# A change to a kernel

A Trainium2 kernel in raw Bass. Each change is traced through the code before it is run; then its result is given, and at the end why.

## The inputs

From the reference program:

~~~python
kernel_name = 'mk_hybrid_d1_jaxref_r8_e87bd2'
~~~

The reference program's inputs, by name, type and shape:

~~~text
L0_attn_a_hidden_state: float32 [1, 1024, 512]
L0_attn_a_wq: float32 [512, 512]
L0_attn_a_bq: float32 [512]
L0_attn_a_wk: float32 [512, 128]
L0_attn_a_bk: float32 [128]
L0_attn_a_wv: float32 [512, 128]
L0_attn_a_bv: float32 [128]
L0_attn_a_wo: float32 [512, 512]
L0_attn_a_bo: float32 [512]
L0_attn_b_scales_q: float32 [4, 4096]
L0_attn_b_scales_k: float32 [4, 1024]
L0_attn_b_scales_v: float32 [4, 1024]
L0_attn_b_scales_o: float32 [32, 512]
L0_attn_b_qw_q: int32 [512, 4096]
L0_attn_b_qw_k: int32 [512, 1024]
L0_attn_b_qw_v: int32 [512, 1024]
L0_attn_b_qw_o: int32 [4096, 512]
L0_ffn_W_base: float32 [512, 512]
L0_ffn_b_base: float32 [512]
L0_ffn_W_router: float32 [8, 512]
L0_ffn_A: float32 [8, 16, 512]
L0_ffn_B: float32 [8, 512, 16]
~~~

## The kernel

This version passes the check below. Parts that the changes do not touch are left out, as marked.

~~~python
from contextlib import ExitStack
import numpy as np
import concourse.bass as bass
from concourse import mybir
P = 128
S = 1024
D = 512
T = S // P
KC = D // P
HALF = S // 2
NH = 32
G = 8
R = NH // G
HD = D // NH
K_PART = (0, 0, 1, 0, 1, 2)
Q_PART = (0, 1, 0, 2, 1, 0)
STACK = HD * len(K_PART)
NEG = 3
KT = S // P
MM = R * (HALF // P) * 2
PTS = 4
VW = 32
BW = R * P + 2 * P
BH = R + 1
SC_B = float(P) ** -0.5
ZERO = 8.0
NE = 8
RANK = 16
# ... lines 29 to 36 stand in the diff
ALU = mybir.AluOpType
ACT = mybir.ActivationFunctionType
AX = mybir.AxisListType
ds = bass.ds
def build(nc, x_d, wq_d, bq_d, wk_d, bk_d, wv_d, bv_d, wo_d, bo_d,
# ... lines 42 to 46 left out
    with ExitStack() as ctx:
        def sb(name, shape, dt=F32):
            return ctx.enter_context(nc.sbuf_tensor(name, shape, dt))
        def sem(name):
            return ctx.enter_context(nc.semaphore(name))
        x = sb("x", [P, T, D])
# ... lines 53 to 74 stand in the diff
            xT = scoped(mem, "xT", [P, KC, S])
            proj = scoped(mem, "proj", [P, 4 * S])
            wq = proj[:, 0:KC * D].rearrange("p (k n) -> p k n", k=KC)
            wkv = proj[:, KC * D:KC * (D + 2 * P)].rearrange("p (k n) -> p k n", k=KC)
            q32 = proj[:, 3 * S:4 * S]
# ... lines 80 to 82 left out
            parts = pieces[:, S:4 * S].bitcast(BF16).rearrange("p (b c n) -> p b c n", b=2, c=3)
# ... lines 84 to 92 left out
            rc = scoped(mem, "rc", [P, 4, R])
            bqk = scoped(mem, "bqk", [P, 8])
            bv = scoped(mem, "bv", [P, P])
            bo = scoped(mem, "bo", [P, D])
# ... lines 97 to 126 stand in the diff
        s_wo = sem("s_wo")
        s_cst = sem("s_cst")
# ... lines 129 to 147 left out
        s_we = sem("s_we")
# ... lines 149 to 163 left out
        s_xb = sem("s_xb")
# ... lines 165 to 170 left out
        s_fy = sem("s_fy")
        s_fx = sem("s_fx")
        s_dve = sem("s_dve")
        s_nat = [sem(f"s_nat{b}") for b in range(T // 2)]
        s_out = sem("s_out")
        s_tab = sem("s_tab")
        s_wl = [sem(f"s_wl{c}") for c in range(KC + R)]
        s_wh = sem("s_wh")
        s_wlp = sem("s_wlp")
        s_wld = sem("s_wld")
        s_xl = sem("s_xl")
        s_dq = sem("s_dq")
        s_pj = sem("s_pj")
        s_rope = sem("s_rope")
        s_rpa = sem("s_rpa")
        s_vb = sem("s_vb")
# ... lines 187 to 200 stand in the diff
        s_ql = sem("s_qk_lo")
        s_op = sem("s_op")
# ... lines 203 to 219 stand in the diff
            for t in range(T):
                sp.dma_start(xnat[:, t, :], x_nat[t]).then_inc(s_x[t], 16)
                if t == 0:
                    sp.dma_start(ident[:], ident_d).then_inc(s_cst, 16)
            sp.dma_start(wkv[:, :, 0:P], wk_d.rearrange("(k p) n -> p k n", p=P)).then_inc(s_wqkv, 16)
            sp.dma_start(bqk[:, 0:4], bq_d.rearrange("(j p) -> p j", p=P), allow_slow_non_contiguous=True).then_inc(s_wqkv, 16)
            sp.dma_start(bqk[:, 4:5], bk_d.rearrange("(j p) -> p j", p=P), allow_slow_non_contiguous=True).then_inc(s_wqkv, 16)
# ... lines 227 to 232 stand in the diff
                sp.wait_ge(s_p3, n + 1)
                sp.dma_start(scratch[n].rearrange("c p n -> p c n"), parts[:, n % 2]).then_inc(s_scr[n], 16)
                sp.wait_ge(s_scr[n], 16)
                for b in range(len(K_PART)):
                    rows = slice(HD * b, HD * b + HD)
                    dst, part = (ks[rows], K_PART[b]) if j == 4 else (qs[rows, 8 * j:8 * j + 8, :], Q_PART[b])
# ... lines 239 to 247 left out
            sp.dma_start(wo, wo_d.rearrange("(k p) n -> p k n", p=P)).then_inc(s_wo, 16)
            sp.wait_ge(s_wt, KC + 3)
# ... lines 250 to 263 stand in the diff
                                     s_d[c:c + 1, ds(g * w, w)].rearrange("o n -> (o n)").partition_broadcast(P)).then_inc(s_wl[c], 16)
                else:
                    h = c - KC
                    sp.dma_start(sto[:, h, :].bitcast(I32), qo_d[ds(g * (R * P) + h * P, P), :]).then_inc(s_wl[c], 16)
                    sp.dma_start(scale[:, c % 2, 0:D],
                                 so_d[ds(g * R + h, 1), :].rearrange("o n -> (o n)").partition_broadcast(P)).then_inc(s_wl[c], 16)
            load_chunk(0, 0)
            load_chunk(0, 1)
            for t in range(T):
# ... lines 273 to 275 left out
                if t % 2:
                    sp.wait_ge(s_fx, t + 1)
                    for n in (t - 1, t):
                        for f in range(2):
# ... lines 280 to 292 stand in the diff
            sp.wait_ge(s_out, 16 * T)
        @block.gpsimd
        def _(pool):
            pool.iota(iota8i[:], pattern=[[1, NE]], base=0, channel_multiplier=0).then_inc(s_set, 1)
# ... lines 297 to 306 left out
            for t in range(T):
                pool.tensor_tensor(x[:, t, :], x[:, t, :], bo[:], ALU.add).then_inc(s_xb, 1)
            pool.wait_ge(s_vx, 2)
            pool.tensor_copy(vcur[:], vx[:, :, 0, :]).then_inc(s_vc, 1)
# ... lines 311 to 339 stand in the diff
                dst = xT if dst is None else dst
                act.wait_ge(s_st, phase + 1)
# ... lines 342 to 392 left out
            def high_parts(g, c):
                act.wait_ge(s_dq, g * 8 + c + 1)
                if c < KC:
                    nc.scalar.activation(wh[:, c, :], stq[:, c, :], ACT.Copy).then_inc(s_wh, 1)
                else:
                    nc.scalar.activation(woh[:, c - KC, :], sto[:, c - KC, :], ACT.Copy).then_inc(s_wh, 1)
            def mixture(q):
                for t in range(T):
                    i = T * q + t
                    act.wait_ge(s_fd, i + 1)
                    nc.scalar.activation(rts[:, t % 2, 1:2], rts[:, t % 2, 0:1], ACT.Exp).then_inc(s_fe, 1)
                    act.wait_ge(s_ft, i + 1)
                    nc.scalar.activation(hidT[:, t % 2, :], ps[:, 6, 0:P], ACT.Copy).then_inc(s_fc, 1)
                    if q == 0 and t < KC:
                        high_parts(0, t)
            mixture(0)
            norm(2, xTh)
            def values(v, par, t):
                act.wait_ge(s_pj, v + 1)
                nc.scalar.activation(vh[:, v_slot(t, par), :], ps[:, 7, P:2 * P], ACT.Copy).then_inc(s_vb, 1)
            def turned(v, t):
# ... lines 414 to 477 stand in the diff
        def _(dve):
            links = [0]
            def link(ins):
                ins.then_inc(s_dve, 1)
                links[0] += 1
                dve.wait_ge(s_dve, links[0])
            def norm(phase, src, ready, low=None):
                for t in range(T):
                    ready(t)
                    ins = nc.vector.bn_stats(stats[:, t, :], src[:, t, :])
# ... lines 488 to 523 left out
            for c in range(2):
                dve.wait_ge(s_v, c + 1)
                nc.vector.tensor_tensor(
                    vx[:, 4 * c:4 * c + 4, :, 0:HD],
                    ps[:, 6 + c, :].rearrange("p (t g d) -> p t g d", t=4, g=G),
                    bv[:].rearrange("p (t g d) -> p t g d", t=1, g=G).broadcast_to([P, 4, G, HD]),
# ... lines 530 to 546 stand in the diff
                    i = u * MM + k
                    dve.wait_ge(s_mm, i + 1)
                    nc.vector.tensor_reduce(mx[:, f, k // 2, k % 2:k % 2 + 1], ps[:, k % 2, :], AX.X, ALU.max).then_inc(s_mx, 1)
            def negate(u, f, first=False):
# ... lines 551 to 620 left out
            def dequantise(g, c):
                if c < KC:
                    dve.wait_ge(s_wl[c], g * 96 + 96)
                    w, sc = stq[:, c, :], scale[:, c % 2, :]
                else:
                    dve.wait_ge(s_wl[c], g * 32 + 32)
                    w, sc = sto[:, c - KC, :], scale[:, c % 2, 0:D]
                nc.vector.scalar_tensor_tensor(w, w.bitcast(I32), -ZERO, sc, ALU.add, ALU.mult).then_inc(s_dq, 1)
            def mixture(q, buf):
                def add(t):
                    i = T * q + t
                    dve.wait_ge(s_fy, i + 1)
                    dve.wait_ge(s_xb, T * (q + 1) + t + 1)
                    nc.vector.tensor_tensor(buf[:, t, :], buf[:, t, :], ps[:, 4 + t % 2, :], ALU.add).then_inc(s_fx, 1)
# ... lines 635 to 641 left out
            mixture(0, x)
            def low_tokens(t):
                dve.wait_ge(s_xt, 2 * T + t + 1)
                c = slice(t * P, (t + 1) * P)
# ... lines 646 to 677 stand in the diff
                                               qTh[:].rearrange("p h n -> p (h n)").bitcast(F32), ALU.mult,
                                               ALU.subtract).then_inc(s_ql, 1)
                c = slice(t * P, (t + 1) * P)
                nc.vector.tensor_tensor(kTl[:, c], ps[:, 7, 0:P], kTh[:, c].bitcast(F32), ALU.subtract).then_inc(s_ql, 1)
            def output_low(g, c):
                dve.wait_ge(s_wh, g * 8 + KC + c + 1)
                nc.vector.tensor_tensor(wol[:, c, :], sto[:, c, :], woh[:, c, :].bitcast(F32),
                                        ALU.subtract).then_inc(s_wld, 1)
# ... lines 686 to 753 stand in the diff
        @block.tensor
        def _(pe):
            mm = nc.tensor.matmul
            def norm(phase):
                for t in range(T):
# ... lines 759 to 762 left out
                    for k in range(KC):
                        ins = nc.tensor.transpose(ps[:, i % 2, k * P:(k + 1) * P], xh[:, t % 2, k * P:(k + 1) * P], ident[:])
# ... lines 765 to 893 left out
            for i in range(T):
# ... lines 895 to 897 left out
                for c in range(4):
                    ins = mm(ps[:, i % 2, :], oall[:, 4 * f + c, b * P:(b + 1) * P], wo[:, c, :],
# ... lines 900 to 918 stand in the diff
                    ins.then_inc(s_fh, 1)
# ... lines 920 to 931 stand in the diff
                    mm(out, lh, rh, start=(start and i == 0), stop=False)
# ... lines 933 to 947 stand in the diff
                    dst = ps[:, 6, h * P:(h + 1) * P] if h < R else ps[:, 7, 0:P]
# ... lines 949 to 1031 stand in the diff
        'L0_attn_b_qw_o', 'L0_ffn_W_base', 'L0_ffn_b_base', 'L0_ffn_W_router', 'L0_ffn_A', 'L0_ffn_B']
def constants():
# ... lines 1034 to 1036 left out
    cos = np.concatenate([np.cos(ang), np.cos(ang)], axis=1).astype(f)
    sin = np.concatenate([-np.sin(ang), np.sin(ang)], axis=1).astype(f)
    mask = np.where(np.tril(np.ones((P, P), bool)), 0.0, -3e38).astype(f)
    return {"ident": np.eye(P, dtype=f), "cos": cos, "sin": sin, "mask": mask}
def kernel(**inputs):
# ... lines 1042 to 1045 left out
    for name, a in [(n, inputs[n]) for n in _INS] + list(constants().items()):
        a = np.ascontiguousarray(a)
        arrays[f"in_{name}_dram"] = a
        args.append(nc.dram_tensor(f"in_{name}_dram", a.shape, mybir.dt.from_np(a.dtype), kind="ExternalInput").ap())
    args.append(nc.dram_tensor("out_0_dram", (1, S, D), F32, kind="ExternalOutput").ap())
# ... lines 1051 to 1053 left out
~~~

## The check

Each version is built for the chip and then run in the instruction-level simulator with its race detector on. The run must end, and the outputs must be finite and agree with the reference within bounds. A version can fail by a data race, a semaphore race, a deadlock, NaN or inf, wrong values, a read of memory that it has not written, or a refusal by the build. The simulator fills memory that was never written with NaN and refuses most reads of bytes that still belong to an earlier tile.

## Change 1, to the kernel above

~~~diff
--- before.py
+++ after.py
@@ -29,8 +29,13 @@
 ER = NE * RANK
 SCALING = 2.0
 EPS = 1e-5
+PSCALE = 2.0 ** 15
+FW = KC * D + KC * NE + KC * ER + 2 * D
+PSLOT = (0, 1, 2, 0)
+HALF_D = P // 2
 F32 = mybir.dt.float32
 F32R = mybir.dt.float32r
+F16 = mybir.dt.float16
 BF16 = mybir.dt.bfloat16
 I32 = mybir.dt.int32
 U32 = mybir.dt.uint32
@@ -53,22 +58,29 @@
         xnat = sb("xnat", [P, T, D])
         ident = sb("ident", [P, P])
         identb = sb("identb", [P, P], BF16)
-        wbT = sb("wbT", [P, KC, D])
-        wrT = sb("wrT", [P, KC, NE])
-        aT = sb("aT", [P, KC, ER])
-        bT = sb("bT", [P, D])
-        bb = sb("bb", [P, D])
-        xh = sb("xh", [P, 2, D])
+        fw = sb("fw", [P, FW])
+        tmp = sb("tmp", [P, 2 * D + 2 * ER])
+        xh = tmp[:, 0:2 * D].rearrange("p (b n) -> p b n", b=2)
+        hid = tmp[:, 2 * D:2 * D + 2 * ER].rearrange("p (b n) -> p b n", b=2)
         stats = sb("stats", [P, T, 6])
         mv = sb("mv", [P, T, 2])
         nrm = sb("nrm", [P, 6, T])
-        hid = sb("hid", [P, 2, ER])
         hidT = sb("hidT", [P, 2, P])
         iota8 = sb("iota8", [P, NE])
         iota8i = sb("iota8i", [P, NE], I32)
         rt8 = sb("rt8", [P, 2, 2, NE])
         rti = sb("rti", [P, 2, NE], U32)
         rts = sb("rts", [P, 2, 8])
+        svT = sb("svT", [P, KC, G])
+        sgv = sb("sgv", [P, 3, G])
+        def ffn_weights(block):
+            parts, at = [], 0
+            for n in (KC * D, KC * NE, KC * ER, D, D):
+                parts.append(block[:, at:at + n])
+                at += n
+            wbT_, wrT_, aT_ = (w.rearrange("p (k n) -> p k n", k=KC) for w in parts[0:3])
+            return wbT_, wrT_, aT_, parts[3], parts[4]
+        wbT, wrT, aT, bT, bb = ffn_weights(fw[:])
         def scoped(mem, name, shape, dt=F32):
             return mem.enter_context(nc.sbuf_tensor(name, shape, dt))
         with ExitStack() as mem:
@@ -97,30 +109,37 @@
         wo = xT[:, 0:2, :].rearrange("p a (b n) -> p (a b) n", b=2)
         raw = x[:, 0:KC, :]
         with ExitStack() as mem:
-            pTh, pTl = (scoped(mem, f"pT{c}", [P, PTS, R * P], F32R) for c in "hl")
             xTh, xTl = (scoped(mem, f"xT{c}", [P, KC, S], F32R) for c in "hl")
             wh, wl = (scoped(mem, f"w{c}", [P, KC, BW], F32R) for c in "hl")
             woh, wol = (scoped(mem, f"wo{c}", [P, R, D], F32R) for c in "hl")
-            stq = scoped(mem, "stq", [P, KC, BW])
-            sto = scoped(mem, "sto", [P, R, D])
+            st = scoped(mem, "st", [P, KC * BW + R * D])
             scale = scoped(mem, "scale", [P, 2, BW])
             qTh, qTl = (scoped(mem, f"qT{c}", [P, R, P], F32R) for c in "hl")
             kTh, kTl = (scoped(mem, f"kT{c}", [P, S], F32R) for c in "hl")
-            vh, vl = (scoped(mem, f"v{c}", [P, T + 1, P], F32R) for c in "hl")
+            vh, vl = (scoped(mem, f"v{c}", [P, T + 2, P], F16) for c in "hl")
             cTh, cTl = (scoped(mem, f"cT{c}", [P, R, P], F32R) for c in "hl")
-            rc1 = scoped(mem, "rc1", [P, BH * P])
-            rc2 = scoped(mem, "rc2", [P, BH * P])
-            cos = scoped(mem, "cosines", [P, T, P])
-            sin = scoped(mem, "sines", [P, T, P])
+            cos = scoped(mem, "cosines", [P, T, HALF_D])
             mask = scoped(mem, "mask", [P, P], BF16)
             nmb = scoped(mem, "nmb", [P, R])
             den = scoped(mem, "den", [P, R])
             rden = scoped(mem, "rden", [P, R])
+            hl = scoped(mem, "hl", [P, R, 2 * S], F16)
+            hlT1 = scoped(mem, "hlT1", [P, R, 2 * T, P], F16)
+        stq = st[:, 0:KC * BW].rearrange("p (k n) -> p k n", k=KC)
+        sto = st[:, KC * BW:].rearrange("p (h n) -> p h n", h=R)
+        hlT0 = fw[:, 0:R * (T - 1) * P].bitcast(F16).rearrange("p (h b n) -> p h b n", h=R, b=2 * (T - 1))
+        hlT = (hlT0, hlT1)
+        late = ffn_weights(st[:, 0:FW])
+        rc1, rc2 = tmp[:, 0:BH * P], tmp[:, BH * P:2 * BH * P]
+        mask32 = hl[:, 0, 0:2 * P].bitcast(F32)
         pr = x[:].rearrange("p (h b) n -> p h (b n)", h=R)
+        sin = pr[:, R - 1, :].rearrange("p (t n) -> p t n", t=T)
         def v_slot(t, par):
-            return t if t else T * par
+            return t if t > 1 else t + T * par
         ps = ctx.enter_context(nc.psum_tensor("ps", [P, 8, 512], F32))
         scratch = nc.dram_tensor("scratch", (5, 3, P, S), BF16, kind="Internal").ap()
+        fw_d = nc.dram_tensor("fw_d", (P, FW), F32, kind="Internal").ap()
+        sv_n = nc.dram_tensor("sv_n", (KC, G * P), F32, kind="Internal").ap()
         s_x = [sem(f"s_x{t}") for t in range(T)]
         s_wqkv = sem("s_wqkv")
         s_xr = sem("s_xr")
@@ -187,14 +206,18 @@
         s_qkT = sem("s_qkT")
         s_qke = sem("s_qke")
         s_sc = sem("s_sc")
-        s_pd = sem("s_pd")
         s_nb = sem("s_nb")
         s_eb = sem("s_eb")
+        s_dn = sem("s_dn")
         s_rd = sem("s_rd")
-        s_pn = sem("s_pn")
-        s_pt = sem("s_pt")
-        s_ph = sem("s_ph")
-        s_pl = sem("s_pl")
+        s_hi = sem("s_p_hi")
+        s_lo = sem("s_p_lo")
+        s_tp = [sem(f"s_turned{h}") for h in range(R)]
+        s_sv = sem("s_sv")
+        s_svn = sem("s_svn")
+        s_svs = sem("s_svs")
+        s_fws = sem("s_fws")
+        s_fw2 = sem("s_fw2")
         s_pvb = sem("s_pvb")
         s_ch_b = sem("s_ctx_hi")
         s_cx = sem("s_ctx_lo")
@@ -203,17 +226,22 @@
         s_xo = sem("s_xo")
         def flat(bank, n):
             return ps[:, bank:bank + 2, :].rearrange("p b n -> p (b n)")[:, 0:n]
-        CHUNKS = {0: (), 1: (), 2: (), 3: (0,), 4: (1, 2), 5: (3, 4), 6: (5, 6), 7: (7,)}
-        PT_PER_G = sum(t + 1 for t in range(T))
-        PT_BANK = (5, 1, 3, 4)
-        HALVED = (1, 2)
-        SHORT = 4
-        LATE_VALUES = 3
-        TURN = 4
-        def key_tile(g, t, kt):
-            return g * PT_PER_G + t * (t + 1) // 2 + kt
-        def after(g, par, t):
-            return (g, par, t + 1) if t < T - 1 else (g + 1, 1 - par, 0)
+        CHUNKS = {4: (0, 1), 5: (2, 3), 6: (4, 5), 7: (6, 7)}
+        LOADS = {2: (0, 1), 4: (2, 3), 5: (4, 5), 6: (6, 7)}
+        def before(g, t, k):
+            return (g, t - k) if t >= k else (g - 1, t - k + T)
+        def after(g, t):
+            return (g, t + 1) if t < T - 1 else (g + 1, 0)
+        def exists(g, t):
+            return not (isinstance(g, int) and g < 0)
+        def steps(step, eng):
+            for g, t in [(0, t) for t in range(T)] + [(1, 0), (1, 1)]:
+                step(g, t, g % 2)
+            with eng.Fori(0, G // 2 - 1) as gg:
+                for g, t in [(0, t) for t in range(2, T)] + [(1, t) for t in range(T)] + [(2, 0), (2, 1)]:
+                    step(gg * 2 + (g + 1), t, (g + 1) % 2)
+            for t in range(2, T):
+                step(G - 1, t, (G - 1) % 2)
         block = ctx.enter_context(nc.Block())
         @block.sync
         def _(sp):
@@ -227,6 +255,7 @@
             sp.dma_start(wq, wq_d.rearrange("(k p) n -> p k n", p=P)).then_inc(s_wqkv, 16)
             sp.dma_start(wkv[:, :, P:], wv_d.rearrange("(k p) n -> p k n", p=P)).then_inc(s_wqkv, 16)
             sp.dma_start(bv[:], bv_d.partition_broadcast(P)).then_inc(s_wqkv, 16)
+            sp.dma_start(svT[:], sv_d.rearrange("c (g p) -> p c g", p=P), allow_slow_non_contiguous=True).then_inc(s_sv, 16)
             sp.dma_start(raw, wb_d.rearrange("(t p) d -> p t d", p=P)).then_inc(s_raw, 16)
             for n, j in enumerate((4, 0, 1, 2, 3)):
                 sp.wait_ge(s_p2, n + 1)
@@ -250,14 +279,19 @@
             for b in range(T // 2):
                 sp.dma_start(x[:, 2 * b:2 * b + 2, :], x_il[:, b]).then_inc(s_xr, 16)
             sp.dma_start(bo[:], bo_d.partition_broadcast(P)).then_inc(s_xr, 16)
-            sp.dma_start(bb[:], bb_d.partition_broadcast(P)).then_inc(s_xr, 16)
+            sp.dma_start(bb, bb_d.partition_broadcast(P)).then_inc(s_xr, 16)
+            sp.wait_ge(s_svn, 3)
+            sp.dma_start(sv_n.rearrange("c (g p) -> p c g", p=P), svT[:], allow_slow_non_contiguous=True).then_inc(s_svs, 16)
+            sp.wait_ge(s_xr, 16 * 6)
+            sp.wait_ge(s_we, KC + 3)
+            sp.dma_start(fw_d, fw[:]).then_inc(s_fws, 16)
+            sp.wait_ge(s_svs, 16)
             sp.wait_ge(s_xa, T)
-            sp.dma_start(cos[:], cos_d.rearrange("(t p) d -> p t d", p=P)).then_inc(s_tab, 16)
-            sp.dma_start(sin[:], sin_d.rearrange("(t p) d -> p t d", p=P)).then_inc(s_tab, 16)
-            sp.dma_start(rc2[:, 0:P], mask_d).then_inc(s_tab, 16)
+            sp.dma_start(cos[:], cos_d[:, 0:HALF_D].rearrange("(t p) d -> p t d", p=P)).then_inc(s_tab, 16)
+            sp.dma_start(mask32, mask_d).then_inc(s_tab, 16)
             def load_chunk(g, c):
                 if c < KC:
-                    for c0, w, w_d, s_d in ((0, R * P, qq_d, sq_d), (R * P, P, qk_d, sk_d), (R * P + P, P, qv_d, sv_d)):
+                    for c0, w, w_d, s_d in ((0, R * P, qq_d, sq_d), (R * P, P, qk_d, sk_d), (R * P + P, P, qv_d, sv_n)):
                         sp.dma_start(stq[:, c, c0:c0 + w].bitcast(I32),
                                      w_d[c * P:(c + 1) * P, ds(g * w, w)]).then_inc(s_wl[c], 16)
                         sp.dma_start(scale[:, c % 2, c0:c0 + w],
@@ -280,13 +314,36 @@
                             sp.dma_start(xnat[f:P:2, n, :],
                                          x[HALF // 8 * (n % 2):HALF // 8 * (n % 2) + HALF // 8, 2 * (t // 2) + f, :]
                                          ).then_inc(s_nat[t // 2], 16)
-            with sp.Fori(0, G - 1) as g:
-                for c in range(KC + R):
-                    if c < 2:
-                        sp.wait_ge(s_wld, g * R + 1)
-                    else:
-                        sp.wait_ge(s_dq, g * 8 + 8 + c - 1)
-                    load_chunk(g + 1, c)
+            sp.wait_ge(s_nat[T // 2 - 1], 64)
+            sp.dma_start(sin, sin_d.rearrange("(t p) d -> p t d", p=P)).then_inc(s_tab, 16)
+            def hold(what, count):
+                if not isinstance(count, int):
+                    count = sp.to_reg(count)
+                sp.wait_ge(s_tab, 48)
+                sp.wait_ge(what, count)
+            def step(g, t, par):
+                u = g * T + t
+                for h in range(R):
+                    hold(s_lo, u * R + h + 1)
+                    if h == 0 and exists(*before(g, t, 2)):
+                        hold(s_pvb, u - 1)
+                    sp.dma_start_transpose(hlT[t % 2][:, h, 0:2 * (t + 1), :],
+                                           hl[:, h, 0:2 * (t + 1) * P]).then_inc(s_tp[h], 16)
+                    if h == 1 and not (isinstance(g, int) and g == G - 1):
+                        for c in LOADS.get(t, ()):
+                            if c < 2:
+                                hold(s_wlp, g * KC + KC)
+                                hold(s_dq, g * 8 + 8)
+                            else:
+                                hold(s_dq, g * 8 + 8 + c - 1)
+                            if c == KC:
+                                hold(s_wld, g * R + R)
+                            load_chunk(g + 1, c)
+            steps(step, sp)
+            sp.wait_ge(s_wld, G * R)
+            sp.wait_ge(s_wlp, G * KC)
+            sp.wait_ge(s_fws, 16)
+            sp.dma_start(st[:, 0:FW], fw_d).then_inc(s_fw2, 16)
             for t in range(T):
                 sp.wait_ge(s_fx, T + t + 1)
                 sp.dma_start(out_nat[t], xnat[:, t, :]).then_inc(s_out, 16)
@@ -311,29 +368,28 @@
             with pool.Fori(1, G) as g:
                 pool.wait_ge(s_pv, g * (2 * KT))
                 pool.tensor_copy(vcur[:], vx[:, :, ds(g, 1), :].rearrange("p t g w -> p t (g w)")).then_inc(s_vc, 1)
-            def add_base_bias(buf, phase):
+            def add_base_bias(buf, phase, bias):
                 for t in range(T):
                     pool.wait_ge(s_xh, T * phase + t + 1)
-                    pool.tensor_tensor(buf[:, t, :], buf[:, t, :], bb[:], ALU.add).then_inc(s_xb, 1)
-            add_base_bias(x, 1)
+                    pool.tensor_tensor(buf[:, t, :], buf[:, t, :], bias, ALU.add).then_inc(s_xb, 1)
+            add_base_bias(x, 1, bb)
             def rope_add(v):
                 pool.wait_ge(s_rope, v * 4 + 4)
-                pool.tensor_tensor(rc1[:], rc1[:], rc2[:], ALU.add).then_inc(s_rpa, 1)
+                pool.tensor_tensor(rc1, rc1, rc2, ALU.add).then_inc(s_rpa, 1)
             def low_parts(g):
                 for c in range(KC):
                     pool.wait_ge(s_wh, g * 8 + c + 1)
                     pool.tensor_tensor(wl[:, c, :], stq[:, c, :], wh[:, c, :].bitcast(F32), ALU.subtract).then_inc(s_wlp, 1)
-            def group(g, last):
-                for t in range(T - 1 if last else T):
+            def step(g, t, par):
+                if not (isinstance(g, int) and g == G - 1 and t == T - 1):
                     rope_add(g * T + t + 1)
-                    if t == T - 2 and not last:
-                        low_parts(g + 1)
+                if t == T - 2 and not (isinstance(g, int) and g == G - 1):
+                    low_parts(g + 1)
             low_parts(0)
             rope_add(0)
-            with pool.Fori(0, G - 1) as g:
-                group(g, False)
-            group(G - 1, True)
-            add_base_bias(xnat, 3)
+            steps(step, pool)
+            pool.wait_ge(s_fw2, 16)
+            add_base_bias(xnat, 3, late[4])
         @block.scalar
         def _(act):
             def norm(phase, dst=None):
@@ -414,64 +470,69 @@
                 act.wait_ge(s_qkT, v + 1)
                 nc.scalar.activation(qTh[:].rearrange("p h n -> p (h n)"), ps[:, 6, :], ACT.Copy, scale=SC_B).then_inc(s_qke, 1)
                 nc.scalar.activation(kTh[:, t * P:(t + 1) * P], ps[:, 7, 0:P], ACT.Copy).then_inc(s_qke, 1)
-            def front(g, par, t, last):
+            def context_high(g, t):
+                u = g * T + t
+                summed, freed = u + 1, u
+                if not isinstance(u, int):
+                    summed, freed = act.to_reg(summed), act.to_reg(freed)
+                act.wait_ge(s_svn, 3)
+                if exists(*before(g, t, 1)):
+                    act.wait_ge(s_op, freed)
+                act.wait_ge(s_pvb, summed)
+                nc.scalar.activation(cTh[:].rearrange("p h n -> p (h n)"), ps[:, 5, :], ACT.Copy,
+                                     scale=sgv[:, 2, ds(g, 1)]).then_inc(s_ch_b, 1)
+            def step(g, t, par):
                 u = g * T + t
                 n = (t + 1) * P
+                last = isinstance(g, int) and g == G - 1
+                end = last and t == T - 1
+                g2, t2 = after(g, t)
                 def exponentials(h):
                     act.wait_ge(s_nb, u * R + h + 1)
-                    nc.scalar.activation(pr[:, h, 0:n], flat(2 * (h % 2), n), ACT.Exp, bias=nmb[:, h:h + 1],
+                    nc.scalar.activation(pr[:, PSLOT[h], 0:n], flat(2 * (h % 2), n), ACT.Exp, bias=nmb[:, h:h + 1],
                                          accum_out=den[:, h:h + 1]).then_inc(s_eb, 1)
-                def weigh(h):
-                    act.wait_ge(s_rd, u * R + h + 1)
-                    nc.scalar.activation(pr[:, h, 0:n], pr[:, h, 0:n], ACT.Copy, scale=rden[:, h:h + 1]).then_inc(s_pn, 1)
+                def high(h):
+                    if h % 2 == 0:
+                        act.wait_ge(s_rd, u * 2 + h // 2 + 1)
+                    if exists(*before(g, t, 1)):
+                        act.wait_ge(s_tp[h], u * 16)
+                    nc.scalar.activation(hl[:, h, 0:n], pr[:, PSLOT[h], 0:n], ACT.Copy,
+                                         scale=rden[:, h:h + 1]).then_inc(s_hi, 1)
+                if t == 2:
+                    if exists(*before(g, t, 3)):
+                        act.wait_ge(s_op, g * T)
+                    high_parts(g, 4)
+                    high_parts(g, 5)
+                if not end:
+                    values(u + 1, par if t < T - 1 else 1 - par, t2)
+                more = t == T - 2 and not last
+                if more:
+                    high_parts(g + 1, 0)
                 exponentials(0)
+                if more:
+                    high_parts(g + 1, 1)
                 exponentials(1)
-                weigh(0)
-                if t == 1:
+                high(0)
+                if t == 2:
                     high_parts(g, 6)
                     high_parts(g, 7)
-                end = last and t == T - 1
-                _, p2, t2 = after(g, par, t)
-                if t < LATE_VALUES and not end:
-                    values(u + 1, p2, t2)
                 exponentials(2)
+                high(1)
+                if more:
+                    high_parts(g + 1, 2)
                 exponentials(3)
-                if t >= LATE_VALUES and not end:
-                    values(u + 1, p2, t2)
-                weigh(2)
-                if t == T - 2 and not last:
-                    high_parts(g + 1, 0)
-            def back(g, par, t, last):
-                u = g * T + t
-                for kt in range(t + 1):
-                    act.wait_ge(s_pt, key_tile(g, t, kt) + 1)
-                    if kt >= PTS:
-                        act.wait_ge(s_pvb, key_tile(g, t, kt - PTS) + 1)
-                    nc.scalar.activation(pTh[:, kt % PTS, :], ps[:, PT_BANK[kt % PTS], :], ACT.Copy).then_inc(s_ph, 1)
-                    if kt == min(t, TURN) and not (last and t == T - 1):
-                        turned(u + 1, (t + 1) % T)
-                    if t == T - 2 and not last and kt in (2, 4):
-                        high_parts(g + 1, kt // 2)
-                if t == T - 2 and not last:
+                high(2)
+                high(3)
+                if more:
                     high_parts(g + 1, 3)
-                act.wait_ge(s_pvb, key_tile(g, t, t) + 1)
-                nc.scalar.activation(cTh[:].rearrange("p h n -> p (h n)"), ps[:, 2, :], ACT.Copy).then_inc(s_ch_b, 1)
-                if t == 0:
-                    high_parts(g, 4)
-                    high_parts(g, 5)
+                if not end:
+                    turned(u + 1, t2)
+                if exists(*before(g, t, 1)):
+                    context_high(*before(g, t, 1))
             values(0, 0, 0)
             turned(0, 0)
-            front(0, 0, 0, False)
-            with act.Fori(0, G // 2 - 1) as gg:
-                for par in range(2):
-                    for t in range(T):
-                        back(gg * 2 + par, par, t, False)
-                        front(*after(gg * 2 + par, par, t), False)
-            for n in range(2 * T):
-                g, par, t = G - 2 + n // T, n // T, n % T
-                back(g, par, t, g == G - 1)
-                if n < 2 * T - 1:
-                    front(*after(g, par, t), g == G - 1 or t == T - 1)
+            steps(step, act)
+            context_high(G - 1, T - 1)
             norm(3)
             mixture(1)
         @block.vector
@@ -530,17 +591,25 @@
                     ALU.add).then_inc(s_vx, 1)
             for n in range(2, 5):
                 q_parts(n)
+            dve.wait_ge(s_sv, 16)
+            nc.vector.tensor_reduce(sgv[:, 0, :], svT[:].rearrange("p c g -> p g c"), AX.X, ALU.max,
+                                    apply_absolute_value=True).then_inc(s_svn, 1)
+            dve.wait_ge(s_svn, 1)
+            link(nc.vector.tensor_scalar(sgv[:, 0, :], sgv[:, 0, :], 1e-30, None, ALU.max))
+            nc.vector.tensor_scalar(sgv[:, 2, :], sgv[:, 0, :], 1.0 / PSCALE, None, ALU.mult).then_inc(s_svn, 1)
+            link(nc.vector.reciprocal(sgv[:, 1, :], sgv[:, 0, :]))
+            nc.vector.tensor_tensor(svT[:], svT[:], sgv[:, 1:2, :].broadcast_to([P, KC, G]), ALU.mult).then_inc(s_svn, 1)
             for n in range(KC + 3):
                 dve.wait_ge(s_wt, n + 1)
                 src = ps[:, n % 2, :]
                 if n < KC:
                     dst = wbT[:, n, :]
                 elif n == KC:
-                    dst, src = aT[:], src.rearrange("p (k n) -> p k n", k=KC)
+                    dst, src = aT, src.rearrange("p (k n) -> p k n", k=KC)
                 elif n == KC + 1:
-                    dst = bT[:]
+                    dst = bT
                 else:
-                    dst, src = wrT[:], src[:, 0:KC * NE].rearrange("p (k n) -> p k n", k=KC)
+                    dst, src = wrT, src[:, 0:KC * NE].rearrange("p (k n) -> p k n", k=KC)
                 nc.vector.tensor_copy(dst, src).then_inc(s_we, 1)
             def maxima(u, f, k0, k1):
                 for k in range(k0, k1):
@@ -646,32 +715,38 @@
                 nc.vector.tensor_tensor(xTl[:, :, c], ps[:, t % 2, :].rearrange("p (k n) -> p k n", k=KC),
                                         xTh[:, :, c].bitcast(F32), ALU.subtract).then_inc(s_xl, 1)
             norm(2, xnat, lambda t: dve.wait_ge(s_nat[t // 2], 64), low_tokens)
-            def rope_cos(v, par, t, first=False):
+            def rope_cos(v, par, t):
                 dve.wait_ge(s_vb, v + 1)
                 slot = v_slot(t, par)
-                nc.vector.tensor_tensor(vl[:, slot, :], ps[:, 7, P:2 * P], vh[:, slot, :].bitcast(F32),
+                nc.vector.tensor_tensor(vl[:, slot, :], ps[:, 7, P:2 * P], vh[:, slot, :],
                                         ALU.subtract).then_inc(s_rope, 1)
-                if not first:
+                if not (isinstance(v, int) and v == 0):
                     dve.wait_ge(s_qkT, v)
-                nc.vector.tensor_tensor(rc1[:].rearrange("p (h d) -> p h d", h=BH), rotary_in(),
-                                        cos[:, t:t + 1, :].broadcast_to([P, BH, P]), ALU.mult).then_inc(s_rope, 1)
+                nc.vector.tensor_tensor(rc1.rearrange("p (h a d) -> p h a d", h=BH, a=2),
+                                        rotary_in().rearrange("p h (a d) -> p h a d", a=2),
+                                        cos[:, t:t + 1, :].unsqueeze(2).broadcast_to([P, BH, 2, HALF_D]),
+                                        ALU.mult).then_inc(s_rope, 1)
             def rotary_in():
                 return ps[:, 6:8, :].rearrange("p b n -> p (b n)")[:, 0:BH * P].rearrange("p (h d) -> p h d", h=BH)
             def rope_sin(t):
                 s = sin[:, t:t + 1, :].broadcast_to([P, BH, P])
-                o = rc2[:].rearrange("p (h d) -> p h d", h=BH)
+                o = rc2.rearrange("p (h d) -> p h d", h=BH)
                 for a, b in ((0, P // 2), (P // 2, 0)):
                     nc.vector.tensor_tensor(o[:, :, a:a + P // 2], rotary_in()[:, :, b:b + P // 2], s[:, :, a:a + P // 2],
                                             ALU.mult).then_inc(s_rope, 1)
             def maximum(u, h, n):
                 dve.wait_ge(s_sc, u * R + h + 1)
                 nc.vector.tensor_reduce(nmb[:, h:h + 1], flat(2 * (h % 2), n), AX.X, ALU.max, negate=True).then_inc(s_nb, 1)
-            def invert(u, h):
-                dve.wait_ge(s_eb, u * R + h + 1)
-                nc.vector.reciprocal(rden[:, h:h + 1], den[:, h:h + 1]).then_inc(s_rd, 1)
-            def weigh(u, h, n):
-                dve.wait_ge(s_rd, u * R + h + 1)
-                nc.vector.tensor_scalar(pr[:, h, 0:n], pr[:, h, 0:n], rden[:, h:h + 1], None, ALU.mult).then_inc(s_pd, 1)
+            def invert(u, a):
+                dve.wait_ge(s_eb, u * R + 2 * a + 2)
+                nc.vector.tensor_scalar(rden[:, 2 * a:2 * a + 2], den[:, 2 * a:2 * a + 2], 1.0 / PSCALE, None,
+                                        ALU.mult).then_inc(s_dn, 1)
+                dve.wait_ge(s_dn, u * 2 + a + 1)
+                nc.vector.reciprocal(rden[:, 2 * a:2 * a + 2], rden[:, 2 * a:2 * a + 2]).then_inc(s_rd, 1)
+            def low(u, h, n):
+                dve.wait_ge(s_hi, u * R + h + 1)
+                nc.vector.scalar_tensor_tensor(hl[:, h, n:2 * n], pr[:, PSLOT[h], 0:n], rden[:, h:h + 1], hl[:, h, 0:n],
+                                               ALU.mult, ALU.subtract).then_inc(s_lo, 1)
             def turned(v, t):
                 dve.wait_ge(s_qke, v * 2 + 2)
                 nc.vector.scalar_tensor_tensor(qTl[:].rearrange("p h n -> p (h n)"), ps[:, 6, :], SC_B,
@@ -686,68 +761,59 @@
             def add(v, t):
                 dve.wait_ge(s_op, v + 1)
                 nc.vector.tensor_tensor(xnat[:, t, :], xnat[:, t, :], ps[:, 4, :], ALU.add).then_inc(s_xo, 1)
-            def front(g, par, t, last, first=False):
+            def context_low(g, t):
+                u = g * T + t
+                dve.wait_ge(s_ch_b, u + 1)
+                nc.vector.scalar_tensor_tensor(cTl[:].rearrange("p h n -> p (h n)"), ps[:, 5, :], sgv[:, 2, ds(g, 1)],
+                                               cTh[:].rearrange("p h n -> p (h n)").bitcast(F32),
+                                               ALU.mult, ALU.subtract).then_inc(s_cx, 1)
+            def step(g, t, par):
                 u = g * T + t
                 n = (t + 1) * P
+                last = isinstance(g, int) and g == G - 1
                 end = last and t == T - 1
+                g2, t2 = after(g, t)
+                gp, tp = before(g, t, 1)
+                if exists(gp, tp):
+                    low(u - 1, 2, (tp + 1) * P)
+                    low(u - 1, 3, (tp + 1) * P)
+                if exists(*before(g, t, 3)):
+                    add(u - 3, before(g, t, 3)[1])
+                if t == 2:
+                    output_low(g, 0)
+                    output_low(g, 1)
+                if not last:
+                    for c in CHUNKS.get(t, ()):
+                        dequantise(g + 1, c)
+                if not end:
+                    rope_cos(u + 1, par if t < T - 1 else 1 - par, t2)
+                    rope_sin(t2)
                 maximum(u, 0, n)
                 maximum(u, 1, n)
                 invert(u, 0)
-                if not last:
-                    for c in CHUNKS[t]:
-                        dequantise(g + 1, c)
-                if t == 1:
+                maximum(u, 2, n)
+                low(u, 0, n)
+                if t == 2:
                     output_low(g, 2)
                     output_low(g, 3)
-                _, p2, t2 = after(g, par, t)
-                maximum(u, 2, n)
+                maximum(u, 3, n)
+                low(u, 1, n)
                 invert(u, 1)
-                maximum(u, 3, n)
-                if t < LATE_VALUES and not end:
-                    rope_cos(u + 1, p2, t2)
-                weigh(u, 1, n)
-                if t < LATE_VALUES and not end:
-                    rope_sin(t2)
-                invert(u, 2)
-                invert(u, 3)
-                weigh(u, 3, n)
-                if t >= LATE_VALUES and not end:
-                    rope_cos(u + 1, p2, t2)
-                    rope_sin(t2)
-                if t not in HALVED and not first:
-                    add(u - 1, (t - 1) % T)
-            def back(g, par, t, last):
-                u = g * T + t
-                for kt in range(t + 1):
-                    dve.wait_ge(s_ph, key_tile(g, t, kt) + 1)
-                    nc.vector.tensor_tensor(pTl[:, kt % PTS, :], ps[:, PT_BANK[kt % PTS], :],
-                                            pTh[:, kt % PTS, :].bitcast(F32), ALU.subtract).then_inc(s_pl, 1)
-                    if kt == min(t, TURN) and not (last and t == T - 1):
-                        turned(u + 1, (t + 1) % T)
-                if t in HALVED:
-                    add(u - 1, t - 1)
-                dve.wait_ge(s_ch_b, u + 1)
-                nc.vector.tensor_tensor(cTl[:].rearrange("p h n -> p (h n)"), ps[:, 2, :],
-                                        cTh[:].rearrange("p h n -> p (h n)").bitcast(F32), ALU.subtract).then_inc(s_cx, 1)
-                if t == 0:
-                    output_low(g, 0)
-                    output_low(g, 1)
+                if not end:
+                    turned(u + 1, t2)
+                if exists(gp, tp):
+                    context_low(gp, tp)
             dve.wait_ge(s_tab, 48)
-            link(nc.vector.tensor_copy(mask[:], rc2[:, 0:P]))
-            rope_cos(0, 0, 0, True)
+            link(nc.vector.tensor_copy(mask[:], mask32))
+            rope_cos(0, 0, 0)
             rope_sin(0)
             turned(0, 0)
-            front(0, 0, 0, False, True)
-            with dve.Fori(0, G // 2 - 1) as gg:
-                for par in range(2):
-                    for t in range(T):
-                        back(gg * 2 + par, par, t, False)
-                        front(*after(gg * 2 + par, par, t), False)
-            for n in range(2 * T):
-                g, par, t = G - 2 + n // T, n // T, n % T
-                back(g, par, t, g == G - 1)
-                if n < 2 * T - 1:
-                    front(*after(g, par, t), g == G - 1 or t == T - 1)
+            steps(step, dve)
+            low(G * T - 1, 2, S)
+            low(G * T - 1, 3, S)
+            add(G * T - 3, T - 3)
+            context_low(G - 1, T - 1)
+            add(G * T - 2, T - 2)
             add(G * T - 1, T - 1)
             norm(3, xnat, lambda t: dve.wait_ge(s_xo, (G - 1) * T + t + 1))
             mixture(1, xnat)
@@ -900,19 +966,20 @@
                              start=(c == 0), stop=(c == 3))
                 ins.then_inc(s_wom, 1)
             norm(1)
-            def mixture(q):
+            def mixture(q, weights):
+                wb, wr, wa, wbt, _ = weights
                 def low_rank(t):
                     i = T * q + t
                     pe.wait_ge(s_hw, i + 1)
                     nc.tensor.transpose(ps[:, 6, 0:P], hid[:, t % 2, :], ident[:]).then_inc(s_ft, 1)
                     pe.wait_ge(s_fc, i + 1)
-                    mm(ps[:, 4 + t % 2, :], hidT[:, t % 2, :], bT[:], start=False, stop=True).then_inc(s_fy, 1)
+                    mm(ps[:, 4 + t % 2, :], hidT[:, t % 2, :], wbt, start=False, stop=True).then_inc(s_fy, 1)
                 for t in range(T):
                     i = T * q + t
                     pe.wait_ge(s_xt, T * (2 * q + 1) + t + 1)
                     if i >= 2:
                         pe.wait_ge(s_hw, i - 1)
-                    for w, c0, c1 in ((wrT, 0, NE), (aT, NE, NE + ER)):
+                    for w, c0, c1 in ((wr, 0, NE), (wa, NE, NE + ER)):
                         for k in range(KC):
                             ins = mm(ps[:, 2 + t % 2, c0:c1], xT[:, k, t * P:(t + 1) * P], w[:, k, :],
                                      start=(k == 0), stop=(k == KC - 1))
@@ -920,12 +987,12 @@
                     if i >= 2:
                         pe.wait_ge(s_fx, i - 1)
                     for k in range(KC):
-                        mm(ps[:, 4 + t % 2, :], xT[:, k, t * P:(t + 1) * P], wbT[:, k, :],
+                        mm(ps[:, 4 + t % 2, :], xT[:, k, t * P:(t + 1) * P], wb[:, k, :],
                            start=(k == 0), stop=False)
                     if t >= 1:
                         low_rank(t - 1)
                 low_rank(T - 1)
-            mixture(0)
+            mixture(0, (wbT, wrT, aT, bT, bb))
             norm(2)
             def products(out, left, right, start, stop):
                 for i, ((lh, ll), (rh, rl)) in enumerate(zip(left, right)):
@@ -933,15 +1000,16 @@
                     mm(out, lh, rl, start=False, stop=False)
                     ins = mm(out, ll, rh, start=False, stop=(stop and i == len(left) - 1))
                 return ins
-            def project(v, g, t, half):
-                if half == 0 and t == 0:
-                    pe.wait_ge(s_wlp, g * KC + KC)
+            def project(v, t, half):
                 c = slice(t * P, (t + 1) * P)
                 c0, c1 = ((0, R * P), (R * P, BW))[half]
-                ins = products(ps[:, 6 + half, 0:c1 - c0], [(xTh[:, k, c], xTl[:, k, c]) for k in range(KC)],
-                               [(wh[:, k, c0:c1], wl[:, k, c0:c1]) for k in range(KC)], True, True)
-                if half == 1:
-                    ins.then_inc(s_pj, 1)
+                return products(ps[:, 6 + half, 0:c1 - c0], [(xTh[:, k, c], xTl[:, k, c]) for k in range(KC)],
+                                [(wh[:, k, c0:c1], wl[:, k, c0:c1]) for k in range(KC)], True, True)
+            def project_all(v, g, t):
+                if t == 0:
+                    pe.wait_ge(s_wlp, g * KC + KC)
+                project(v, t, 1)
+                project(v, t, 0).then_inc(s_pj, 1)
             def turn_b(v):
                 pe.wait_ge(s_rpa, v + 1)
                 for h in range(BH):
@@ -949,83 +1017,85 @@
                     ins = nc.tensor.transpose(dst, rc1[:, h * P:(h + 1) * P], ident[:])
                 ins.then_inc(s_qkT, 1)
             def output(v, heads):
-                if 0 in heads:
-                    pe.wait_ge(s_cx, v + 1)
                 ins = products(ps[:, 4, :], [(cTh[:, h, :], cTl[:, h, :]) for h in heads],
                                [(woh[:, h, :], wol[:, h, :]) for h in heads], 0 in heads, R - 1 in heads)
                 if R - 1 in heads:
                     ins.then_inc(s_op, 1)
-            def front(g, par, t, last, first=False):
+            def output_first(g, t):
+                u = g * T + t
+                pe.wait_ge(s_cx, u + 1)
+                if exists(*before(g, t, 1)):
+                    pe.wait_ge(s_xo, u)
+                if t == 0:
+                    pe.wait_ge(s_wld, g * R + 2)
+                output(u, (0, 1))
+            def output_second(g, t):
+                if t == 0:
+                    pe.wait_ge(s_wld, g * R + R)
+                output(g * T + t, (2, 3))
+            def keys(g, t, h):
                 u = g * T + t
                 n = (t + 1) * P
+                if h >= 2:
+                    pe.wait_ge(s_eb, u * R + h - 1)
+                elif exists(*before(g, t, 1)):
+                    pe.wait_ge(s_eb, u * R + h - 1)
+                b = 2 * (h % 2)
+                for c in range(0, n, 512):
+                    w = min(512, n - c)
+                    diag = c + w == n
+                    ins = products(ps[:, b + c // 512, 0:w], [(qTh[:, h, :], qTl[:, h, :])],
+                                   [(kTh[:, c:c + w], kTl[:, c:c + w])], True, not diag)
+                    if diag:
+                        ins = mm(ps[:, b + c // 512, w - P:w], identb[:], mask[:], start=False, stop=True)
+                ins.then_inc(s_sc, 1)
+            def values(g, t, par):
+                u = g * T + t
+                for h in range(R):
+                    pe.wait_ge(s_tp[h], u * 16 + 16)
+                if exists(*before(g, t, 1)):
+                    pe.wait_ge(s_cx, u)
+                buf = hlT[t % 2]
+                for k in range(t + 1):
+                    slot = v_slot(k, par)
+                    hi, lo = buf[:, :, k, :], buf[:, :, t + 1 + k, :]
+                    out = ps[:, 5, :].rearrange("p (h n) -> p h n", h=R)
+                    mm(out, vh[:, slot, :], hi, start=(k == 0), stop=False)
+                    mm(out, vl[:, slot, :], hi, start=False, stop=False)
+                    ins = mm(out, vh[:, slot, :], lo, start=False, stop=(k == t))
+                ins.then_inc(s_pvb, 1)
+            def step(g, t, par):
+                u = g * T + t
+                last = isinstance(g, int) and g == G - 1
                 end = last and t == T - 1
-                g2, _, t2 = after(g, par, t)
+                one, two = before(g, t, 1), before(g, t, 2)
                 pe.wait_ge(s_ql, u * 2 + 2)
-                for h in range(R):
-                    if h == (1 if t < SHORT else 2) and not end:
-                        project(u + 1, g2, t2, 0)
-                    if h == 1 and not first:
-                        pe.wait_ge(s_cx, u)
-                    if h == 2 and t < LATE_VALUES and not end:
-                        project(u + 1, g2, t2, 1)
-                    if h >= 2:
-                        pe.wait_ge(s_eb, u * R + h - 1)
-                    b = 2 * (h % 2)
-                    for c in range(0, n, 512):
-                        w = min(512, n - c)
-                        diag = c + w == n
-                        ins = products(ps[:, b + c // 512, 0:w], [(qTh[:, h, :], qTl[:, h, :])],
-                                       [(kTh[:, c:c + w], kTl[:, c:c + w])], True, not diag)
-                        if diag:
-                            ins = mm(ps[:, b + c // 512, w - P:w], identb[:], mask[:], start=False, stop=True)
-                    ins.then_inc(s_sc, 1)
-                if t >= LATE_VALUES and not end:
-                    project(u + 1, g2, t2, 1)
-                if t == 1:
-                    pe.wait_ge(s_wld, g * R + R)
-                if not first:
-                    output(u - 1, (0, 1) if t in HALVED else range(R))
-            def back(g, par, t, last):
-                u = g * T + t
-                pe.wait_ge(s_pn, u * 2 + 2)
-                pe.wait_ge(s_pd, u * 2 + 2)
-                turn_at = t + 1 if t < TURN else TURN
-                for kt in range(t + PTS):
-                    if kt <= t:
-                        if kt == PTS - 1:
-                            pe.wait_ge(s_xo, u)
-                        for h in range(R):
-                            ins = nc.tensor.transpose(ps[:, PT_BANK[kt % PTS], h * P:(h + 1) * P],
-                                                      pr[:, h, kt * P:(kt + 1) * P], ident[:])
-                        ins.then_inc(s_pt, 1)
-                    if kt == turn_at and not (last and t == T - 1):
-                        turn_b(u + 1)
-                    if kt == t + 1 and t in HALVED:
-                        output(u - 1, (2, 3))
-                    if kt >= PTS - 1:
-                        k = kt - PTS + 1
-                        slot = v_slot(k, par)
-                        pe.wait_ge(s_pl, key_tile(g, t, k) + 1)
-                        products(ps[:, 2, :], [(vh[:, slot, :], vl[:, slot, :])],
-                                 [(pTh[:, k % PTS, :], pTl[:, k % PTS, :])], k == 0, k == t).then_inc(s_pvb, 1)
+                if not end:
+                    project_all(u + 1, *after(g, t))
+                keys(g, t, 0)
+                keys(g, t, 1)
+                if exists(*two):
+                    output_first(*two)
+                keys(g, t, 2)
+                keys(g, t, 3)
+                if exists(*one):
+                    values(*one, par if t >= 1 else 1 - par)
+                if not end:
+                    turn_b(u + 1)
+                if exists(*two):
+                    output_second(*two)
             pe.wait_ge(s_xl, T)
-            project(0, 0, 0, 0)
-            project(0, 0, 0, 1)
+            project_all(0, 0, 0)
             turn_b(0)
-            front(0, 0, 0, False, True)
-            with pe.Fori(0, G // 2 - 1) as gg:
-                for par in range(2):
-                    for t in range(T):
-                        back(gg * 2 + par, par, t, False)
-                        front(*after(gg * 2 + par, par, t), False)
-            for n in range(2 * T):
-                g, par, t = G - 2 + n // T, n // T, n % T
-                back(g, par, t, g == G - 1)
-                if n < 2 * T - 1:
-                    front(*after(g, par, t), g == G - 1 or t == T - 1)
-            output(G * T - 1, range(R))
+            steps(step, pe)
+            output_first(G - 1, T - 2)
+            values(G - 1, T - 1, (G - 1) % 2)
+            output_second(G - 1, T - 2)
+            output_first(G - 1, T - 1)
+            output_second(G - 1, T - 1)
             norm(3)
-            mixture(1)
+            pe.wait_ge(s_fw2, 16)
+            mixture(1, late)
 _INS = ['L0_attn_a_hidden_state', 'L0_attn_a_wq', 'L0_attn_a_bq', 'L0_attn_a_wk', 'L0_attn_a_bk', 'L0_attn_a_wv',
         'L0_attn_a_bv', 'L0_attn_a_wo', 'L0_attn_a_bo', 'L0_attn_b_scales_q', 'L0_attn_b_scales_k',
         'L0_attn_b_scales_v', 'L0_attn_b_scales_o', 'L0_attn_b_qw_q', 'L0_attn_b_qw_k', 'L0_attn_b_qw_v',
~~~

### Trace

1. The diff in order.
- Constants: `PSCALE`, `FW`, `PSLOT`, `F16`.
- Buffers: FFN weights go into one `fw`. `xh`, `hid`, `rc1`, `rc2` share `tmp`. `svT` and `sgv` are new, `pTh/pTl` go, `v` becomes F16 with T+2 slots, `cos` is halved, `sin` lies in `pr` slot 3, `hl` and `hlT1` are new, `hlT0` lies over `fw`, and `late` over `st`.
- Semaphores: `s_hi`, `s_lo`, `s_tp[h]`, `s_sv*`, `s_fws`, `s_fw2`, `s_dn`.
- SP: scale round trip, `fw` save and reload, DMA transposes, new load schedule.
- Pool, ACT, DVE, PE: a new `step` pipeline. Scores use banks 0-3, output 4, PV 5, projection 6-7.

2. Space. Outside the scope: x and xnat 32768, ident and identb 768, fw 14464, tmp 5120, stats/mv/nrm 448, hidT 1024, iota and router 320, svT and sgv 224. Sum 55136.
Second scope: xT pair 32768, w 24576, wo 16384, st 20480, scale 6144, q 4096, k 8192, v 5120, c 4096, cos 2048, mask 256, small 48, hl 16384, hlT1 16384. Sum 156976.
The total is 212112 bytes against about 212,800. It fits with about 700 to spare. The first scope is partly left out; its base grows by only 224.

3. Overlays. FW = 2048+32+512+1024 = 3616 words; `hlT0` needs 4*7*128 = 3584 words, and even t reaches 6, so 14 blocks. It fits. `tmp` is 1280 words = 2*640, so `rc1/rc2` fit.
Does `rc1` overwrite a live `xh`? `rope_cos(0)` waits `s_vb`, which follows `s_pj`, which PE posts after the norm(2) transposes. Matmuls complete in program order, so it closes.
Removing `pTh/pTl` puts `xTh` exactly on the old `xT` (4096 words). norm(2) writes it only after PE transposes issued behind mixture(0)'s matmuls. It closes.

4. `sin` in x slots 6-7. The last DMA readers are the four at t=7, and SP waits `s_nat[3]` for 64. Exponentials write slots 0-2 only, after DVE has waited for every `s_nat`. `mask32` in `hl` is copied by DVE before head 0's first `high`, which depends on later DVE work.

5. Scale chain. `s_svn` rises 1, 2, 3, and `link` covers the clamp and the reciprocal. SP waits 3 before writing `sv_n`, and `s_svs` 16 before any load. ACT waits `s_svn` 3 before reading `sgv[:,2]`; DVE inherits that through `s_ch_b`. Values: `rden` = 2^15/den, so p*2^15 is at most 32768, inside fp16. The context is multiplied by max/2^15. The scaling cancels.

6. `steps` by hand: (0,0..7),(1,0),(1,1); gg=0 gives (1,2..7),(2,0..7),(3,0),(3,1); gg=2 ends at (7,1); the tail is (7,2..7). A symbolic g=7 has `last` False only at t=0,1, where nothing tests it harmfully. Parities agree.

7. Slot sharing. Heads 0 and 3 share pr slot 0. `exponentials(3)` waits `s_nb` 4u+4, from `maximum(3)`, which stands after `low(u,0)`. The next step's `exponentials(0)` waits a maximum issued after `low(u-1,3)`. The waits carry DVE completion, and ACT's own `high` with it, since DVE's `low` has waited for that through `s_hi`. It closes.

8. Transpose buffers. `high(h)` waits `s_tp[h]` at 16u. SP holds `s_pvb` at u-1, so PV 0..u-2 are done before `hlT[t%2]` is rewritten. T is even, so the buffer of u-2 is the same one. PE waits 16u+16. Each `s_tp[h]` has one DMA in flight. The input is 2-byte, all transposes are issued from SP, and the Trainium skill (DMA: Bandwidth & Descriptors) forbids overlap only between different streams.

9. Is the `fw` save still reading when the u=0 transpose writes `hlT0`? `s_fws` is waited only at the end, before `fw_d` is read back. Between them stands `hold`: `sp.wait_ge(s_tab, 48)`. The cos DMA, issued later on the same SP queue, spans 128 partitions as the save does, so both use all 16 engines. The same DMA page says that when a later descriptor on one engine's queue completes, an earlier one has finished reading, though not writing. The hazard here is against a read, and the full 48 covers all engines. It closes physically; whether the detector follows that ordering is the residual doubt.

10. V slots 0, 1, 8, 9 alternate. Slot 2 is rewritten in step (g+1,1), after `s_pj`, which follows PV(g,7) on PE. `wh` is rewritten at t=6 after `values(u+1)` has waited for projection (g,7).

11. Loads. At t=2 chunks 0,1 wait `s_wlp` 4g+4 and `s_dq` 8g+8. At t=4 chunk 2 waits 8g+9, given by that step's dequantise of chunk 0. At t=5 chunk 4 waits 8g+11 and `s_wld` 4g+4. At t=6 chunk 7 waits 8g+14, chunk 5's. Each dequantise uses a load from an earlier step, so no cycle forms.

12. Middle step u. DVE starts with `low(u-1,2..3)` and `add(u-3)`, giving `s_xo` u-2, what `output_first(u-2)` needs. `s_cx` u-1 comes from the end of step u-1. PV(u-1) needs the transposes fed by those lows. `context_high(u-1)` needs `s_pvb` u and `s_op` u-1, posted by `output_second(u-2)`. Bank 5 is read by ACT, then DVE, then rewritten after `s_cx`. Banks 6/7 are rewritten after `s_ql` 2u+2; banks 0-3 after the `s_eb` counts.
At t=2, `high_parts(g,4..7)` and the four `output_low` calls each precede the PE wait that needs them, and old `woh` is guarded by `s_op` g*8.

13. Tail. Step 63 gives output 61. Then come `add(61)`, `output_first(62)` with `s_xo` 62, PV 63, output 62, `context_high(63)` with `s_op` 63, `context_low`, `add(62)`, output 63. The order is acyclic. The reload into `st` waits `s_wld` 32, `s_wlp` 32 and `s_fws`; PE and Pool wait `s_fw2` 16.

14. Weighing: no count or region fails. The riskiest access is the first transpose into `hlT0` over `fw`, closed by `sp.wait_ge(s_tab, 48)` through queue order. A detector that refuses that ordering would report a data race; the tight space sum is second. The forecast is a pass.

Verdict before the run: it passes the check (chance of passing: 69 in 100).

### Result

The version passed the check. It also gave the right result on a Trainium2 chip.

## Why change 1 passed

A near version failed with a data race:

~~~text
RaceCondition: Single-core race (core 0)
WRITE(cTh) without proper synchronization with prior op READ(cTh) which is PE instruction #2377, but this WRITE is only synchronized with PE instructions through #2375.
Prior Instruction I-8477 :  PE Matmult out=[dt.float32@ps_set+2048:[[4096, 128], [1, 512]]] in=[dt.float32r@wol_set+1024:[[2048, 128], [1, 512]], dt.float32r@cTh_set+256:[[512, 128], [1, 128]]] start_tensor_calc=False stop_tensor_calc=False tile_size=(128, 128) tile_position=(0, 0) 
[cut]
~~~

From that version to this one:

~~~diff
--- before.py
+++ after.py
@@ -318,5 +318,6 @@
             sp.dma_start(sin, sin_d.rearrange("(t p) d -> p t d", p=P)).then_inc(s_tab, 16)
             def hold(what, count):
-                count = sp.to_reg(count)
+                if not isinstance(count, int):
+                    count = sp.to_reg(count)
                 sp.wait_ge(s_tab, 48)
                 sp.wait_ge(what, count)
@@ -472,6 +473,11 @@
             def context_high(g, t):
                 u = g * T + t
+                summed, freed = u + 1, u
+                if not isinstance(u, int):
+                    summed, freed = act.to_reg(summed), act.to_reg(freed)
                 act.wait_ge(s_svn, 3)
-                act.wait_ge(s_pvb, u + 1)
+                if exists(*before(g, t, 1)):
+                    act.wait_ge(s_op, freed)
+                act.wait_ge(s_pvb, summed)
                 nc.scalar.activation(cTh[:].rearrange("p h n -> p (h n)"), ps[:, 5, :], ACT.Copy,
                                      scale=sgv[:, 2, ds(g, 1)]).then_inc(s_ch_b, 1)
~~~

The easiest place to break is the single `cTh` buffer. In step u+1, PE issues `output_first` of u-1, then `values` of u, `turn_b`, and only then `output_second` of u-1, which still reads heads 2 and 3 of `cTh`. ACT's `context_high` of u overwrites all four heads. Its wait on `s_pvb` at u+1 is met by `values` of u, before those reads.

`act.wait_ge(s_op, freed)`, with `freed` equal to u, closes this. `s_op` reaches u only on the last matmul of `output_second` for u-1.

The near version lacked that wait. Its message names a `cTh` write unordered with a PE matmul reading `cTh_set+256`, head 2, with `wol_set+1024`, also head 2, into bank 4. That is the `mm(out, lh, rl)` of `output_second`. ACT was synchronized only through #2375, likely the last `turn_b` transpose, which ACT's `turned` had awaited through `s_qkT`. The read is #2377, the second matmul after it.

The deciding rule comes from the code and the message: a completion count covers only the PE instructions up to the one that posts it. `cTl` inherits the protection, because `context_low` waits for `s_ch_b`.

The trace in hindsight. The forecast was right. Step 12 decided it: it gave `context_high(u-1)` both needs, "`s_pvb` u and `s_op` u-1, posted by `output_second(u-2)`", and step 13 repeated this for the tail with `s_op` 63. It did not say that `cTh` is the memory at risk, nor that `s_pvb` alone falls short, and step 14 ranked the `hlT0` write as riskiest instead.

The pass settles that the detector accepts the ordering in step 9 and that the build fits the space summed in step 2. Step 3's placement of `xTh` on the old `xT` rested on assumed allocator order and left-out lines, as did step 2's view of the first scope.

To carry over. When a pipelined rewrite splits the reads of a single buffer around another product on PE, check that the writer's wait counts the last read, and not merely the product that supplies the new data.
